# A change to a kernel

A Trainium2 kernel in raw Bass. Each change is traced through the code before it is run; then its result is given, and at the end why.

## The kernel

This version passes the check below. Parts that the changes do not touch are left out, as marked.

~~~python
import concourse.bass as bass
from concourse import mybir
from concourse.alu_op_type import AluOpType as ALU
from contextlib import ExitStack
import numpy as np
F32 = mybir.dt.float32
F32R = mybir.dt.float32r
BF16 = mybir.dt.bfloat16
ACT = mybir.ActivationFunctionType
AX = mybir.AxisListType
P = 128
T = 1024
D = 256
NJ = T // P
NC = D // P
HALF = 512
NH = T // HALF
BANKS = 8
EPS = 1e-5
HEADS, KV_HEADS, DH = 32, 8, 8
GQ = HEADS // KV_HEADS
# ... lines 22 to 24 left out
BIG = 3.0e38
E0, G0, TOPG0, K0, SCALE0 = 16, 4, 2, 4, 2.5
E1, G1, TOPG1, K1, SCALE1 = 64, 8, 4, 6, 2.5
LAYERS = 4
class Order:
    def __init__(self, eng, sem):
        self.eng, self.sem, self.done, self.peak = eng, sem, 0, 0
    def mark(self, ins):
        ins.then_inc(self.sem, 1)
        self.done = self.done + 1
        return ins
    def settle(self):
        self.eng.wait_ge(self.sem, self.done)
    def link(self, ins):
        self.mark(ins)
        self.settle()
class Chip:
    def __init__(self, nc, ctx):
        self.nc, self.ctx = nc, ctx
        self.ps = ctx.enter_context(nc.psum_tensor("ps", [P, BANKS, HALF], F32))
        self.xT = self.sb("xT", [P, NC, T])
        self.h_hi = self.sb("h_hi", [P, NC, T], F32R)
        self.h_lo = self.sb("h_lo", [P, NC, T], F32R)
        self.ident = self.sb("ident", [P, P])
        self.mods = [self.sb(f"mod{i}", [P, 12]) for i in range(2)]
        self.norm_sems = [self.sem("ln_" + s) for s in ("tok", "var", "sd", "rstd", "xna", "xnd", "back", "hi", "hf", "ord")]
        self.norms = 0
        self.warm, self.warmed = self.sb("warm", [P, 16]), 0
    def sb(self, name, shape, dt=F32, ctx=None):
        return (ctx or self.ctx).enter_context(self.nc.sbuf_tensor(name, shape, dt))
    def sem(self, name):
        return self.ctx.enter_context(self.nc.semaphore(name))
    def keep_busy(self, bank, n):
        for _ in range(n):
            self.nc.tensor.matmul(self.ps[:, bank, :], self.ident[:], self.xT[:, 0, 0:HALF], start=True, stop=True)
# ... lines 60 to 64 left out
class Modulation:
    loaded = False
    def __init__(self, nc, chip, ctx, layer, c_cols, wmod):
        n = f"mo{layer}_"
        self.nc, self.chip, self.mod, self.c_cols, self.wmod = nc, chip, chip.mods[layer], c_cols, wmod
        self.w = chip.sb(n + "w", [P, NC, 6 * D], ctx=ctx)
# ... lines 71 to 78 stand in the diff
    def split(self, pool):
        pass
    def activate(self, act):
        act.wait_ge(self.c_done, 16)
        self.nc.scalar.activation(self.c_act[:], self.c_in[:], ACT.Silu).then_inc(self.act_done, 1)
    def products(self, pe, bank):
        pe.wait_ge(self.act_done, 1)
        pe.wait_ge(self.w_in, 16)
        for m in range(6 * NC):
            for k in range(NC):
# ... lines 89 to 99 stand in the diff
        order.mark(nc.vector.tensor_scalar(scales, scales, 1.0, None, ALU.add))
        order.mark(nc.vector.tensor_scalar(sign, gates, 0.0, None, ALU.is_ge))
        order.link(nc.vector.tensor_scalar(minus, gates, -1.0, None, ALU.mult))
# ... lines 103 to 105 left out
        nc.vector.tensor_tensor(gates, sign, size, ALU.mult).then_inc(self.ready, 1)
        dve.wait_ge(self.ready, 1)
def first_load(nc, chip, x, ident, others):
    with ExitStack() as ctx:
        xt = chip.sb("x_tok", [P, NJ, D], ctx=ctx)
        x_in = [chip.sem(f"fl_x{i}") for i in range(NH)]
        id_in, turned = (chip.sem("fl_" + s) for s in ("id", "turned"))
# ... lines 113 to 115 left out
        def _(sp):
            sp.dma_start(chip.ident[:], ident).then_inc(id_in, 16)
# ... lines 118 to 139 left out
def norm(nc, chip, tag, layer, shift, scale, beside, mod=None):
    n = f"ln{tag}_"
    with ExitStack() as ctx:
        xn = chip.sb(n + "xn", [P, NJ, D], ctx=ctx)
        hf = chip.sb(n + "hf", [P, NH * NC, HALF], ctx=ctx)
# ... lines 145 to 149 left out
        tok_ready, var_ready, sd_ready, rstd_ready, xn_act, xn_dve, back_ready, hi_ready, hf_ready, order_sem = chip.norm_sems
# ... lines 151 to 187 left out
        def _(dve):
# ... lines 189 to 198 left out
            nc.vector.tensor_scalar(var[:], mv[:, :, 1], EPS, None, ALU.add).then_inc(var_ready, 1)
# ... lines 200 to 206 left out
                .then_inc(rstd_ready, 1)
            for j in (2, 3, 6, 7):
                nc.vector.tensor_scalar(xn[:, j, :], chip.ps[:, j // 2, (j % 2) * D:(j % 2 + 1) * D],
# ... lines 210 to 216 stand in the diff
                if i % 2 == 0:
                    dve.wait_ge(back_ready, 2 * k + half + 1)
                    nc.vector.tensor_scalar(hf[:, i + 1, :], chip.ps[:, 4 + i + 1, :],
                                            mod_col(chip, layer, scale, 1), mod_col(chip, layer, shift, 1),
                                            ALU.mult, ALU.add).then_inc(hf_ready, 1)
# ... lines 222 to 251 left out
def three_parts(pe_out, nc, w_hi, w_lo, m_hi, m_lo, chunks, last_inc=None):
# ... lines 253 to 261 left out
    def __init__(self, nc, chip, ctx, wq, wk, wv, rep_q, rep_k, lanes):
        self.nc = nc
        self.sources = (wq, 0, D), (wk, D, D + 64), (wv, D + 64, D + 128)
        self.constants = rep_q, rep_k, lanes
        self.raw = chip.sb("ap_w", [P, NC, D + 2 * 64], ctx=ctx)
        self.wd = [chip.sb(f"ap_wd{i}", [P, NC, 5, 2, 64], F32R, ctx) for i in range(2)]
        self.wv = [chip.sb(f"ap_wv{i}", [P, NC, 64], F32R, ctx) for i in range(2)]
        self.rk = chip.sb("ap_rk", [P, KV_HEADS, P], ctx=ctx)
        self.rk_r = chip.sb("ap_rk_r", [P, KV_HEADS, P], F32R, ctx)
        self.rq = chip.sb("ap_rq", [P, 2, P], ctx=ctx)
        self.lane = chip.sb("ap_lane", [P, 2], ctx=ctx)
        self.w_in, self.c_in, self.w_split, self.r_ready, self.order_sem = (
            chip.sem("ap_" + s) for s in ("w", "c", "split", "r", "sord"))
    def load(self, sp):
        rep_q, rep_k, lanes = self.constants
# ... lines 277 to 282 left out
        nc, order = self.nc, Order(pool, self.order_sem)
        pool.wait_ge(self.w_in, 48)
        wide = [self.raw[:, k, 0:5 * 64].rearrange("p (t n) -> p t n", t=5).unsqueeze(2).to_broadcast([P, 5, 2, 64])
                for k in range(NC)]
# ... lines 287 to 304 left out
    def __init__(self, nc, chip, ctx, weights_ctx, wq, wk, wv, wo, rep_q, rep_k, lanes):
        self.nc, self.chip, self.wo = nc, chip, wo
        self.qT = chip.sb("a_qT", [P, 5, T], F32R, ctx)
        self.krep = chip.sb("a_krep", [P, KV_HEADS, T], F32R, ctx)
        self.vall = chip.sb("a_vall", [P, KV_HEADS, NJ, QUAD], ctx=ctx)
        self.repq_r = chip.sb("a_repq_r", [P, 2, P], F32R, ctx)
        self.id_r = chip.sb("a_id_r", [P, P], F32R, ctx)
        self.out = chip.sb("a_out", [P, NJ, D], ctx=ctx)
        self.kk = [chip.sb(f"a_kk{i}", [P, GQ, T], F32R, ctx) for i in range(2)]
        self.wo_raw = chip.sb("a_wo", [P, NC, D], ctx=ctx)
        self.wo_in, self.zeroed, self.kk_done = (chip.sem("a_" + s) for s in ("wo_in", "zeroed", "kk_done"))
        self.weights = Attention0Weights(nc, chip, weights_ctx, wq, wk, wv, rep_q, rep_k, lanes)
# ... lines 317 to 328 left out
        mm, hi_done, freed, rep_mm, v_mm, rep_a, rep_d, zeroed = (
            chip.sem("ap_" + s) for s in ("mm", "hi", "free", "rmm", "vmm", "ra", "rd", "z"))
# ... lines 331 to 396 left out
    ps = chip.ps
    UNITS, STEPS = KV_HEADS * NH, NJ
    LEAD = 10
    SLOTS, LAG = 4, 2
# ... lines 401 to 412 left out
        m4 = chip.sb("ac_m4", [P, 2, 4, P], F32R, ctx)
        rinv = chip.sb("ac_ri", [P, 2, 4, GQ], ctx=ctx)
        (score_full, score_free, max_full, max_free, m_ready, pv_mm, o_out, zeroed, order_sem) = (
            chip.sem("ac_" + s) for s in ("sful", "sfre", "mful", "mfre", "mrdy", "pv", "out", "zero", "ord"))
# ... lines 417 to 523 left out
            def turn(u):
                pe.wait_ge(o_out, u + 1)
                bank = m_bank(("turn", u))
                for q in range(4):
                    last = nc.tensor.transpose(ps[:, bank, q * P:(q + 1) * P], ot[:, u % 2, q * P:(q + 1) * P],
                                               chip.ident[:])
                last.then_inc(max_full, 1)
# ... lines 531 to 643 left out
def attention0_output(nc, chip, att):
    with ExitStack() as ctx:
        w_raw, out = att.wo_raw, att.out
        w_hi = chip.sb("ao_wh", [P, NC, D], F32R, ctx)
        w_lo = chip.sb("ao_wl", [P, NC, D], F32R, ctx)
        w_split, turned, hi_done, lo_done, mm, order_sem = (
            chip.sem("ao_" + s) for s in ("ws", "turned", "hi", "lo", "mm", "ord"))
        block = ctx.enter_context(nc.Block())
        @block.vector
        def _(dve):
# ... lines 654 to 657 left out
            for i in range(NH * NC):
                half, c = i // NC, i % NC
                cols = slice(half * HALF, (half + 1) * HALF)
# ... lines 661 to 663 left out
            for i in range(NH * NC):
                half, c = i // NC, i % NC
                cols = slice(half * HALF, (half + 1) * HALF)
# ... lines 667 to 677 left out
        def _(pe):
# ... lines 679 to 684 left out
            pe.wait_ge(w_split, 1)
            for i in range(NH * NC):
                half, c = i // NC, i % NC
                cols = slice(half * HALF, (half + 1) * HALF)
                pe.wait_ge(lo_done, (half + 1) * NC)
                three_parts(chip.ps[:, 4 + i, :], nc,
                            lambda k: w_hi[:, k, c * P:(c + 1) * P], lambda k: w_lo[:, k, c * P:(c + 1) * P],
                            lambda k: chip.h_hi[:, k, cols], lambda k: chip.h_lo[:, k, cols],
                            range(NC)).then_inc(mm, 1)
class Router:
    loaded = False
    BANK = 6
    def __init__(self, nc, chip, ctx, tag, gate_w, gate_b, tri, n_experts, n_groups, top_groups, top_k, scaling):
        self.nc, self.chip, self.sources, E, G = nc, chip, (gate_w, gate_b, tri), n_experts, n_groups
        self.E, self.G, self.top_groups, self.top_k, self.scaling = E, G, top_groups, top_k, scaling
        ES, JG = E // G, NJ * G
        n = f"r{tag}_"
# ... lines 702 to 715 stand in the diff
            chip.sem(n + s) for s in ("w", "b", "ws", "so", "lg", "sg", "st", "kp", "cwr", "tu", "rdy", "ord"))
    def load(self, sp):
        gate_w, gate_b, tri = self.sources
        E, G = self.E, self.G
        sp.dma_start(self.raw[:], gate_w.rearrange("(k p) n -> p k n", p=P)).then_inc(self.w_in, 16)
        sp.dma_start(self.bias[:], gate_b.rearrange("(a e) -> a e", a=1).to_broadcast([P, E])).then_inc(self.b_in, 16)
        sp.dma_start(self.tri[:], tri[:, 0:G, 0:G]).then_inc(self.b_in, 16)
    def split(self, pool):
        order = Order(pool, self.split_order)
        pool.wait_ge(self.w_in, 16)
        order.link(self.nc.gpsimd.tensor_copy(self.hi[:], self.raw[:]))
        self.nc.gpsimd.tensor_tensor(self.lo[:], self.raw[:], self.hi[:].bitcast(F32), ALU.subtract)\
            .then_inc(self.w_split, 1)
    def logits(self, pe):
        chip, E = self.chip, self.E
        pe.wait_ge(self.w_split, 1)
        for half in range(NH):
            cols = slice(half * HALF, (half + 1) * HALF)
# ... lines 734 to 737 left out
    def turn_scores(self, pe):
        for j in range(NJ):
            if j % 4 == 0:
                pe.wait_ge(self.sig_done, j // 4 + 1)
            last = self.nc.tensor.transpose(self.chip.ps[:, self.BANK, j * self.E:(j + 1) * self.E],
                                            self.scoreT[:, j * P:(j + 1) * P], self.chip.ident[0:self.E, 0:self.E])
        last.then_inc(self.score_turned, 1)
# ... lines 745 to 752 stand in the diff
        for half in range(NH):
            act.wait_ge(self.logit_mm, half + 1)
# ... lines 755 to 757 left out
    def choose(self, dve, between):
        nc, E, G, top, top_groups, top_k, scaling = (self.nc, self.E, self.G, self.top, self.top_groups,
                                                     self.top_k, self.scaling)
        ES, JG = E // G, NJ * G
        score, biased, bias, tri_t, gsum, gmask, gfill, cmp_a, cmp_b, masked, replaced, best, wsum, winv, cw = (
            self.score, self.biased, self.bias, self.tri, self.gsum, self.gmask, self.gfill, self.cmp_a, self.cmp_b,
# ... lines 764 to 770 stand in the diff
        order.link(tt(biased[:], turned, bias[:].unsqueeze(1).to_broadcast([P, NJ, E]), ALU.add))
        nc.vector.tensor_copy(score[:], turned).then_inc(self.kept, 1)
# ... lines 773 to 785 left out
        other = gsum[:].unsqueeze(2).to_broadcast([P, NJ, G, G])
# ... lines 787 to 790 left out
        between()
        order.link(tt(cmp_a[:], cmp_a[:], cmp_b[:], ALU.max))
# ... lines 793 to 803 stand in the diff
        order.settle()
        between()
# ... lines 806 to 811 left out
        dve.wait_ge(self.kept, 1)
        order.link(tt(masked[:], masked[:], score[:], ALU.mult))
        order.link(nc.vector.tensor_reduce(wsum[:], masked[:], AX.X, ALU.add))
        order.link(ts(wsum[:], wsum[:], 1e-20, None, ALU.add))
# ... lines 816 to 1060 stand in the diff
                    cols = slice(half * HALF, (half + 1) * HALF)
                    nc.vector.scalar_tensor_tensor(chip.xT[:, c, cols], chip.ps[:, c * NH + half, :],
                                                   mod_col(chip, layer, 5, c), chip.xT[:, c, cols], ALU.mult, ALU.add)
class Attention1Weights:
    loaded = False
    SCALE = float(D) ** -0.5
    def __init__(self, nc, chip, ctx, matrices, biases):
        self.nc, self.matrices, self.biases = nc, matrices, biases
        self.raw = chip.sb("b_wraw", [P, 4, NC, D], BF16, ctx)
        self.b_raw = chip.sb("b_braw", [P, 4, LAYERS, NC], BF16, ctx)
        self.w = chip.sb("b_w", [P, 4, NC, D], F32R, ctx)
        self.w_in, self.wo_in, self.b_in, self.w_ready, self.order_sem = (
            chip.sem("b_" + s) for s in ("win", "woin", "bin", "wok", "sord"))
    def load_qkv(self, sp, i):
        for n in range(3):
            sp.dma_start(self.raw[:, n], self.matrices[n][i].rearrange("(k p) n -> p k n", p=P))\
                .then_inc(self.w_in, 16)
    def load_o(self, sp, i):
        sp.dma_start(self.raw[:, 3], self.matrices[3][i].rearrange("(k p) n -> p k n", p=P)).then_inc(self.wo_in, 16)
# ... lines 1080 to 1092 left out
def attention1(nc, chip, weights):
    ps = chip.ps
# ... lines 1095 to 1099 left out
    SLOTS = 3
# ... lines 1101 to 1117 left out
        w_in, wo_in, b_in, w_ready = weights.w_in, weights.wo_in, weights.b_in, weights.w_ready
# ... lines 1119 to 1176 left out
                def turn(j):
                    pe.wait_ge(s_norm, i * NJ + (j + 1))
                    if j == 0:
                        pe.wait_ge(v_los, i * VB + VB)
                    else:
                        pe.wait_ge(t_lo, i * NJ + j)
                    for kt in range(NJ):
                        last = nc.tensor.transpose(ps[:, T_BANK + kt // 4, (kt % 4) * P:(kt % 4 + 1) * P],
                                                   pr[:, j % SLOTS, kt * P:(kt + 1) * P], chip.ident[:])
                    last.then_inc(t_mm, 1)
# ... lines 1187 to 1245 left out
            def keep(blocks, i):
                for n, m, c, half, bank in blocks:
                    act.wait_ge(pj_mm, i * PJ + (n + 1))
                    nc.scalar.activation(qk_hi[:, m, c, halfcols(half)], ps[:, bank, :], ACT.Identity,
                                         bias=b[:, m, c:c + 1]).then_inc(pj_hi, 1)
# ... lines 1251 to 1321 left out
            def low(dst, psum, bias, hi, sem):
                nc.vector.scalar_tensor_tensor(dst, psum, bias, hi.bitcast(F32), ALU.add, ALU.subtract)\
                    .then_inc(sem, 1)
            def keep(blocks, i):
                for n, m, c, half, bank in blocks:
                    dve.wait_ge(pj_hi, i * PJ + (n + 1))
                    low(qk_lo[:, m, c, halfcols(half)], ps[:, bank, :], b[:, m, c:c + 1],
                        qk_hi[:, m, c, halfcols(half)], pj_lo)
# ... lines 1330 to 1428 left out
def store(nc, chip, out):
    with ExitStack() as ctx:
        o = chip.sb("s_o", [P, NJ, D], ctx=ctx)
        turned, kept, stored = (chip.sem("s_" + s) for s in ("turned", "kept", "stored"))
        block = ctx.enter_context(nc.Block())
        dst = out.rearrange("a (j p) d -> p (a j) d", p=P)
# ... lines 1435 to 1443 left out
        def _(dve):
            for b in range(NJ // 2):
                dve.wait_ge(turned, b + 1)
                nc.vector.tensor_copy(o[:, 2 * b:2 * b + 2, :],
                                      chip.ps[:, b, :].rearrange("p (j d) -> p j d", j=2)).then_inc(kept, 1)
        @block.sync
        def _(sp):
            for b in range(2):
                sp.wait_ge(kept, 2 * b + 2)
                sp.dma_start(dst[:, 4 * b:4 * b + 4, :], o[:, 4 * b:4 * b + 4, :]).then_inc(stored, 16)
# ... lines 1454 to 1460 stand in the diff
            with ExitStack() as start:
                att = Attention0(nc, chip, stage, start, wq0, wk0, wv0, wo0, rep_q, rep_k, lanes)
                mod = Modulation(nc, chip, start, 0, c0, wmod0)
                first_load(nc, chip, x, ident, (mod, att))
                norm(nc, chip, "0a", 0, 0, 1, (att,), mod)
                attention0_project(nc, chip, att)
            attention0_core(nc, chip, att)
# ... lines 1468 to 1474 stand in the diff
        with ExitStack() as stage:
            weights = Attention1Weights(nc, chip, stage, (wq1, wk1, wv1, wo1), (bq1, bk1, bv1, bo1))
            norm(nc, chip, "1a", 1, 0, 1, (weights,))
# ... lines 1478 to 1484 stand in the diff
def shape_constants():
    c = {"ident": np.eye(P, dtype=np.float32)}
    rep_q = np.zeros((P, 2, P), np.float32)
    rep_k = np.zeros((P, KV_HEADS, P), np.float32)
# ... lines 1489 to 1495 left out
                    rep_k[64 * k_lo + g * DH + d, g, col] = 1
    lanes = np.zeros((P, 2), np.float32)
# ... lines 1498 to 1506 stand in the diff
        return a.transpose(0, 2, 1).reshape(len(a), NC, P, P).transpose(0, 2, 1, 3).reshape(len(a), P, NC * P)
    last = np.concatenate([s_down[None], down]).transpose(0, 2, 1)
    return np.ascontiguousarray(np.concatenate([first(gate, s_gate), first(up, s_up), last], axis=2))
def squared_weights(w1, w2, s_up, s_down):
    i = w1.shape[1]
    up = np.concatenate([s_up.reshape(-1, i, D), w1]).reshape(-1, P, D)
    up = up.transpose(0, 2, 1).reshape(len(up), NC, P, P).transpose(0, 2, 1, 3).reshape(len(up), P, NC * P)
    down = np.concatenate([s_down.T.reshape(-1, i, D), w2.transpose(0, 2, 1)]).reshape(-1, P, D)
    return np.ascontiguousarray(np.concatenate([up, down], axis=2))
def kernel(**inputs):
# ... lines 1517 to 1519 left out
    cols = lambda v: v.reshape(NC, P).T
# ... lines 1521 to 1542 left out
~~~

## The check

Each version is built for the chip and then run in the instruction-level simulator with its race detector on. The run must end, and the outputs must be finite and agree with the reference within bounds. A version can fail by a data race, a semaphore race, a deadlock, NaN or inf, wrong values, a read of memory that it has not written, or a refusal by the build. The simulator fills memory that was never written with NaN and refuses most reads of bytes that still belong to an earlier tile. The race detector takes semaphore waits and drains, with what follows from them, as order. Queue order serves between TensorE's matmuls and transposes, except in the row-tile case below; on another engine it does not order a compute instruction's write after an earlier compute instruction's read, whatever the distance. It also counts as data races, when nothing orders them, two engines on one PSUM bank and 32-partition quadrant, reads included; two matmuls from different row tiles of one tiling mode into one bank and quadrant; and two Pool instructions in which different Q7 cores both read or both write the same 16 partitions, the cores being counted from each operand's start partition. A wait on an engine's compute instruction covers its earlier compute instructions. Most reads of SBUF or PSUM bytes last written under another tensor's name are refused, padding included.

## Change 1, to the kernel above

~~~diff
--- before.py
+++ after.py
@@ -71,8 +71,9 @@
         self.c_in = chip.sb(n + "c", [P, NC], ctx=ctx)
         self.c_act = chip.sb(n + "ca", [P, NC], ctx=ctx)
         self.tmp = chip.sb(n + "t", [P, 3, 2, NC], ctx=ctx)
-        self.w_in, self.c_done, self.act_done, self.mm_done, self.ready, self.order_sem = (
-            chip.sem(n + s) for s in ("w_in", "c_in", "act", "mm", "ready", "ord"))
+        self.raw = chip.sb(n + "raw", [P, 6 * NC], ctx=ctx)
+        self.w_in, self.c_done, self.act_done, self.mm_done, self.kept, self.ready, self.order_sem = (
+            chip.sem(n + s) for s in ("w_in", "c_in", "act", "mm", "kept", "ready", "ord"))
     def load(self, sp):
         sp.dma_start(self.c_in[:], self.c_cols).then_inc(self.c_done, 16)
         sp.dma_start(self.w[:], self.wmod.rearrange("(k p) n -> p k n", p=P)).then_inc(self.w_in, 16)
@@ -89,11 +90,14 @@
                 last = self.nc.tensor.matmul(self.chip.ps[:, bank, m:m + 1], self.w[:, k, m * P:(m + 1) * P],
                                              self.c_act[:, k:k + 1], start=(k == 0), stop=(k == NC - 1))
         last.then_inc(self.mm_done, 1)
-    def columns(self, dve, bank):
+    def keep(self, act, bank):
+        act.wait_ge(self.mm_done, 1)
+        self.nc.scalar.activation(self.raw[:], self.chip.ps[:, bank, 0:6 * NC], ACT.Copy).then_inc(self.kept, 1)
+    def columns(self, dve, source, done):
         nc, tmp = self.nc, self.tmp
         order = Order(dve, self.order_sem)
-        dve.wait_ge(self.mm_done, 1)
-        order.link(nc.vector.tensor_copy(self.mod[:], self.chip.ps[:, bank, 0:6 * NC]))
+        dve.wait_ge(done, 1)
+        order.link(nc.vector.tensor_copy(self.mod[:], source))
         by_kind = self.mod[:].rearrange("p (w c) -> p w c", c=NC)
         scales, gates = by_kind[:, 1::3, :], by_kind[:, 2::3, :]
         sign, size, minus = (tmp[:, i] for i in range(3))
@@ -210,7 +214,7 @@
                                         mv[:, j, 0:1], rstd[:, j:j + 1], ALU.subtract, ALU.mult)\
                     .then_inc(xn_dve, 1)
             if mod:
-                mod.columns(dve, BANKS - 1)
+                mod.columns(dve, chip.ps[:, BANKS - 1, 0:6 * NC], mod.mm_done)
             for i in range(NH * NC):
                 half, c = i // NC, i % NC
                 cols = slice(half * HALF, (half + 1) * HALF)
@@ -702,14 +706,14 @@
         sb = lambda name, shape, dt=F32: chip.sb(n + name, shape, dt, ctx)
         self.raw, self.hi, self.lo = sb("w", [P, NC, E]), sb("wh", [P, NC, E], F32R), sb("wl", [P, NC, E], F32R)
         self.bias, self.tri = sb("b", [P, E]), sb("tri", [P, G, G])
-        self.cwT = sb("cwT", [P, T], F32R)
+        self.cwT = sb("cwT", [E, T])
         self.score, self.biased = sb("s", [P, NJ, E]), sb("sb", [P, NJ, E])
         self.top = [[sb(f"t{lv}{i}", [P, JG, ES >> (lv + 1)]) for i in range(4)] for lv in range(ES.bit_length() - 1)]
         self.gsum, self.gmask, self.gfill = sb("g", [P, NJ, G]), sb("gm", [P, NJ, G]), sb("gf", [P, NJ, G])
         self.cmp_a, self.cmp_b = sb("ca", [P, NJ, G, G]), sb("cb", [P, NJ, G, G])
         self.masked, self.replaced, self.best = sb("m", [P, NJ, E]), sb("rp", [P, NJ, E]), sb("v8", [P, NJ, 8])
         self.wsum, self.winv = sb("ws", [P, NJ]), sb("wi", [P, NJ])
-        self.cw = sb("cw", [P, NJ, P], F32R)
+        self.cw = sb("cw", [P, NJ, E])
         self.scoreT = sb("sT", [E, T])
         (self.w_in, self.b_in, self.w_split, self.split_order, self.logit_mm, self.sig_done, self.score_turned,
          self.kept, self.cw_ready, self.turned, self.ready, self.order_sem) = (
@@ -745,8 +749,8 @@
     def turn(self, pe):
         pe.wait_ge(self.cw_ready, 1)
         for j in range(NJ):
-            last = self.nc.tensor.transpose(self.chip.ps[:, self.BANK + j // 4, (j % 4) * P:(j % 4 + 1) * P],
-                                            self.cw[:, j, :].bitcast(F32), self.chip.ident[:])
+            last = self.nc.tensor.transpose(self.chip.ps[0:self.E, self.BANK + j // 4, (j % 4) * P:(j % 4 + 1) * P],
+                                            self.cw[:, j, :], self.chip.ident[:])
             if j % 4 == 3:
                 last.then_inc(self.turned, 1)
     def scores(self, act):
@@ -764,7 +768,6 @@
             self.masked, self.replaced, self.best, self.wsum, self.winv, self.cw)
         order = Order(dve, self.order_sem)
         tt, ts = nc.vector.tensor_tensor, nc.vector.tensor_scalar
-        order.mark(nc.vector.memset(cw[:].bitcast(mybir.dt.uint32), 0))
         dve.wait_ge(self.b_in, 32)
         dve.wait_ge(self.score_turned, 1)
         turned = self.chip.ps[:, self.BANK, 0:NJ * E].rearrange("p (j e) -> p j e", j=NJ)
@@ -793,11 +796,11 @@
         order.link(nc.vector.tensor_reduce(gmask[:], cmp_a[:], AX.X, ALU.add))
         order.link(ts(gmask[:], gmask[:], float(top_groups), None, ALU.is_lt))
         between()
-        order.link(ts(gfill[:], gmask[:], BIG, -BIG, ALU.mult, ALU.add))
+        order.link(ts(gfill[:], gmask[:], 2.0, -1.0, ALU.mult, ALU.add))
+        order.link(ts(gfill[:], gfill[:], BIG, None, ALU.mult))
         m4 = masked[:].rearrange("p j (g e) -> p (j g) e", g=G)
         wide = [P, JG, ES]
-        order.link(tt(m4, b, gmask[:].rearrange("p j g -> p (j g)").unsqueeze(2).to_broadcast(wide), ALU.mult))
-        order.link(tt(m4, m4, gfill[:].rearrange("p j g -> p (j g)").unsqueeze(2).to_broadcast(wide), ALU.add))
+        order.link(tt(m4, b, gfill[:].rearrange("p j g -> p (j g)").unsqueeze(2).to_broadcast(wide), ALU.min))
         between()
         for j in range(NJ):
             order.mark(nc.vector.max(best[:, j, :], masked[:, j, :]))
@@ -816,245 +819,276 @@
         order.link(nc.vector.reciprocal(winv[:], wsum[:]))
         order.link(ts(winv[:], winv[:], scaling, None, ALU.mult))
         between()
-        order.link(tt(masked[:], masked[:], winv[:].unsqueeze(2).to_broadcast([P, NJ, E]), ALU.mult))
-        order.link(nc.vector.tensor_copy(cw[:, :, 0:E], masked[:]))
-        order.link(tt(cw[:, :, 64:64 + E], masked[:], cw[:, :, 0:E].bitcast(F32), ALU.subtract))
-        nc.vector.tensor_copy(winv[:], wsum[:]).then_inc(self.cw_ready, 1)
+        tt(cw[:], masked[:], winv[:].unsqueeze(2).to_broadcast([P, NJ, E]), ALU.mult).then_inc(self.cw_ready, 1)
     def keep(self, dve):
         for half in range(NH):
             dve.wait_ge(self.turned, half + 1)
             self.nc.vector.tensor_copy(self.cwT[:, half * HALF:(half + 1) * HALF],
-                                       self.chip.ps[:, self.BANK + half, :]).then_inc(self.ready, 1)
+                                       self.chip.ps[0:self.E, self.BANK + half, :]).then_inc(self.ready, 1)
 class Experts:
     loaded = False
-    SLOTS = 3
-    def __init__(self, nc, chip, ctx, tag, source, gated, n_plain, e2):
-        self.nc, self.source, self.gated, self.n_plain, self.e2 = nc, source, gated, n_plain, e2
+    RAWS, CWS = 2, 4
+    def __init__(self, nc, chip, ctx, tag, source, gated, n_plain, n_experts, slots, lag, looped, early, turn_after):
+        self.nc, self.source, self.gated, self.n_plain, self.n_experts = nc, source, gated, n_plain, n_experts
         self.n_units = source.shape[0]
+        self.slots, self.lag, self.early, self.turn_after = slots, lag, early, turn_after
+        self.ahead = n_plain + lag
+        self.static = self.n_units - looped * slots
+        self.loops = looped
         self.ups = 2 if gated else 1
         self.wup = self.ups * NC * P
         wall = self.wup + D
         n = f"e{tag}_"
-        self.raw = [chip.sb(f"{n}raw{i}", [P, wall], ctx=ctx) for i in range(self.SLOTS)]
-        self.w_hi = [chip.sb(f"{n}wh{i}", [P, wall], F32R, ctx) for i in range(self.SLOTS)]
-        self.w_lo = [chip.sb(f"{n}wl{i}", [P, wall], F32R, ctx) for i in range(self.SLOTS)]
-        self.pick = [chip.sb(f"{n}pk{i}", [P, P], F32R, ctx) for i in range(self.SLOTS)]
-        self.e2_t = chip.sb(n + "e2", [P, 64], ctx=ctx)
+        self.raw = [chip.sb(f"{n}raw{i}", [P, wall], ctx=ctx) for i in range(self.RAWS)]
+        self.w_hi = [chip.sb(f"{n}wh{i}", [P, wall], F32R, ctx) for i in range(slots)]
+        self.w_lo = [chip.sb(f"{n}wl{i}", [P, wall], F32R, ctx) for i in range(slots)]
         self.zero = chip.sb(n + "zero", [P, 1], ctx=ctx)
-        self.w_in = [chip.sem(f"{n}win{i}") for i in range(self.SLOTS)]
-        self.e2_in, self.w_split, self.down_mm, self.order_sem = (chip.sem(n + s) for s in ("e2", "ws", "dm", "po"))
-        self.loops = (self.n_units - self.SLOTS) // self.SLOTS
-    def first_units(self, body):
-        for e in range(self.SLOTS):
-            body(e, e, 0, e < self.n_plain)
-    def later_units(self, eng, body):
+        self.w_in = [chip.sem(f"{n}win{i}") for i in range(self.RAWS)]
+        self.w_split, self.down_mm, self.order_sem = (chip.sem(n + s) for s in ("ws", "dm", "po"))
+    def place(self, i, pos, ring, back=0):
+        return (pos - back) % ring, i * (self.slots // ring) + (pos - back) // ring
+    def looped_units(self, eng, body):
         with eng.Fori(0, self.loops) as i:
-            for u in range(self.SLOTS):
-                body(i * self.SLOTS + (self.SLOTS + u), u, i + 1, False)
-        for e in range(self.SLOTS * (self.loops + 1), self.n_units):
-            body(e, e % self.SLOTS, e // self.SLOTS, False)
-    def units(self, eng, body):
-        self.first_units(body)
-        self.later_units(eng, body)
-    def load_unit(self, sp, e, slot, before):
-        if not (isinstance(before, int) and before == 0):
-            sp.wait_ge(self.w_split, e - (self.SLOTS - 1))
+            for u in range(self.slots):
+                body(i * self.slots + (self.static + u), i, self.static + u)
+    def load_unit(self, sp, e, i, pos):
+        slot, _ = self.place(i, pos, self.RAWS)
+        if pos >= self.RAWS:
+            sp.wait_ge(self.w_split, e - (self.RAWS - 1))
         sp.dma_start(self.raw[slot][:], self.source[e]).then_inc(self.w_in[slot], 16)
-    def split_unit(self, pool, order, e, slot, before, plain):
-        nc, n_plain = self.nc, self.n_plain
-        raw, w_hi, w_lo, pick = self.raw[slot], self.w_hi[slot], self.w_lo[slot], self.pick[slot]
-        order.done = e + 1 if plain else e * 2 + (1 - n_plain) if n_plain <= 1 else e * 2 - (n_plain - 1)
-        if not (isinstance(before, int) and before == 0):
-            pool.wait_ge(self.down_mm, e * 2 - (2 * self.SLOTS - 2))
-        pool.wait_ge(self.w_in[slot], before * 16 + 16)
-        def keep(dst, src, zeros):
-            order.link(nc.gpsimd.tensor_tensor(dst, src, zeros, ALU.add))
-        keep(w_hi[:], raw[:], self.zero[:].to_broadcast(list(raw.shape)))
-        if self.gated and not plain:
-            keep(pick[:], self.e2_t[:, bass.ds(e - n_plain, 1)].to_broadcast([P, P]), self.zero[:].to_broadcast([P, P]))
-        elif not plain:
-            keep(pick[:].rearrange("p (a b) -> p a b", a=2),
-                 self.e2_t[:, bass.ds(e * 2 - 2 * n_plain, 2)].unsqueeze(2).to_broadcast([P, 2, 64]),
-                 self.zero[:].unsqueeze(2).to_broadcast([P, 2, 64]))
+    def split_unit(self, pool, order, e, i, pos):
+        nc = self.nc
+        raw_slot, round_ = self.place(i, pos, self.RAWS)
+        slot, _ = self.place(i, pos, self.slots)
+        raw, w_hi, w_lo = self.raw[raw_slot], self.w_hi[slot], self.w_lo[slot]
+        order.done = e + 1
+        if pos >= self.slots:
+            pool.wait_ge(self.down_mm, e * 2 - (2 * self.slots - 2))
+        pool.wait_ge(self.w_in[raw_slot], round_ * 16 + 16)
+        order.link(nc.gpsimd.tensor_tensor(w_hi[:], raw[:], self.zero[:].to_broadcast(list(raw.shape)), ALU.add))
         nc.gpsimd.tensor_tensor(w_lo[:], raw[:], w_hi[:].bitcast(F32), ALU.subtract).then_inc(self.w_split, 1)
-        pool.wait_ge(self.w_split, e + 1)
     def load(self, sp):
-        sp.dma_start(self.e2_t[:], self.e2).then_inc(self.e2_in, 16)
-        self.first_units(lambda e, slot, before, plain: self.load_unit(sp, e, slot, before))
+        for e in range(self.early + self.RAWS):
+            self.load_unit(sp, e, 0, e)
     def split(self, pool):
         order = Order(pool, self.order_sem)
         order.link(self.nc.gpsimd.memset(self.zero[:], 0.0))
-        pool.wait_ge(self.e2_in, 16)
-        for e in range(self.n_plain):
-            self.split_unit(pool, order, e, e, 0, True)
+        for e in range(self.early):
+            self.split_unit(pool, order, e, 0, e)
 def experts(nc, chip, tag, exp, layer, router, mod=None):
-    NP, cwT = exp.n_plain, router.cwT
-    gated, n_units, UPS, WUP, WSLOTS, units = exp.gated, exp.n_units, exp.ups, exp.wup, exp.SLOTS, exp.units
-    w_hi, w_lo, pick, w_split, down_mm = exp.w_hi, exp.w_lo, exp.pick, exp.w_split, exp.down_mm
+    NP, LAG, S, PRE, STATIC, CWS = exp.n_plain, exp.lag, exp.slots, exp.ahead, exp.static, exp.CWS
+    gated, n_units, UPS, WUP = exp.gated, exp.n_units, exp.ups, exp.wup
+    w_hi, w_lo, w_split, down_mm, E = exp.w_hi, exp.w_lo, exp.w_split, exp.down_mm, exp.n_experts
+    RINGS = 4
     n = f"e{tag}_"
     with ExitStack() as ctx:
         a = chip.sb(n + "a", [P, 2, HALF], ctx=ctx)
-        t = chip.sb(n + "t", [P, 2, HALF], ctx=ctx)
-        hf = chip.sb(n + "hf", [P, 2, HALF], ctx=ctx)
-        hh = chip.sb(n + "hh", [P, 2, HALF], F32R, ctx)
-        hl = chip.sb(n + "hl", [P, 2, HALF], F32R, ctx)
-        first_mm, up_mm, pick_mm, a_done, t_done, hf_done, hh_done, hl_done = (
-            chip.sem(n + s) for s in ("fm", "um", "bm", "a", "t", "hf", "hh", "hl"))
+        t = chip.sb(n + "t", [P, S, 2, HALF], ctx=ctx)
+        cwb = chip.sb(n + "cwb", [P, CWS, 2, HALF], ctx=ctx)
+        hf = chip.sb(n + "hf", [P, RINGS, HALF], ctx=ctx)
+        hh = chip.sb(n + "hh", [P, RINGS, HALF], F32R, ctx)
+        hl = chip.sb(n + "hl", [P, RINGS, HALF], F32R, ctx)
+        cw_dram = nc.dram_tensor(n + "cwd", (E, T), F32).ap()
+        first_mm, up_mm, a_done, t_done, hf_done, hh_done, hl_done, cw_out = (
+            chip.sem(n + s) for s in ("fm", "um", "a", "t", "hf", "hh", "hl", "cwo"))
+        cw_in = [chip.sem(f"{n}cwi{i}") for i in range(CWS)]
         block = ctx.enter_context(nc.Block())
-        def first(e):
-            return isinstance(e, int) and e == 0
+        def load_weights(sp, c, i, pos):
+            slot, _ = exp.place(i, pos, CWS, NP)
+            if pos - NP >= CWS:
+                sp.wait_ge(hf_done, c * 2 - (2 * (NP + CWS) - 2))
+            if gated:
+                sp.dma_start(cwb[:, slot].rearrange("p h n -> p (h n)"), cw_dram[c - NP].unsqueeze(0).to_broadcast([P, T]))\
+                    .then_inc(cw_in[slot], 32)
+            else:
+                for k in range(2):
+                    sp.dma_start(cwb[k * 64:(k + 1) * 64, slot].rearrange("p h n -> p (h n)"),
+                                 cw_dram[c * 2 + (k - 2 * NP)].unsqueeze(0).to_broadcast([64, T])).then_inc(cw_in[slot], 16)
         @block.sync
         def _(sp):
-            exp.later_units(sp, lambda e, slot, before, plain: exp.load_unit(sp, e, slot, before))
+            for e in range(exp.early + exp.RAWS, PRE + 1):
+                exp.load_unit(sp, e, 0, e)
+            for half in range(NH):
+                cols = slice(half * HALF, (half + 1) * HALF)
+                sp.wait_ge(router.ready, half + 1)
+                sp.dma_start(cw_dram[:, cols], router.cwT[:, cols]).then_inc(cw_out, 16)
+            sp.wait_ge(cw_out, 16 * NH)
+            for e in range(PRE - 1, STATIC):
+                load_weights(sp, e - (LAG - 1), 0, e - (LAG - 1))
+                if e + 2 < STATIC:
+                    exp.load_unit(sp, e + 2, 0, e + 2)
+            def body(e, i, pos):
+                exp.load_unit(sp, e, i, pos)
+                load_weights(sp, e - (LAG - 1), i, pos - (LAG - 1))
+            exp.looped_units(sp, body)
+            for c in range(n_units - (LAG - 1), n_units):
+                load_weights(sp, c, 0, c)
+        def hl_of(eng, op, v, pos, source):
+            eng.wait_ge(hh_done, v + 1)
+            if pos >= RINGS:
+                eng.wait_ge(down_mm, v - (RINGS - 1))
+            op(hl[:, pos % RINGS, :], source, hh[:, pos % RINGS, :].bitcast(F32), ALU.subtract).then_inc(hl_done, 1)
         @block.gpsimd
         def _(pool):
             order = Order(pool, exp.order_sem)
-            exp.split_unit(pool, order, NP, NP, 0, False)
-            for u in range(2 * NP):
-                pool.wait_ge(hh_done, u + 1)
-                if u >= 2:
-                    pool.wait_ge(down_mm, u - 1)
-                nc.gpsimd.tensor_tensor(hl[:, u % 2, :], hf[:, u % 2, :], hh[:, u % 2, :].bitcast(F32), ALU.subtract)\
-                    .then_inc(hl_done, 1)
-            for e in range(NP + 1, WSLOTS):
-                exp.split_unit(pool, order, e, e, 0, False)
-            exp.later_units(pool, lambda e, slot, before, plain:
-                            exp.split_unit(pool, order, e, slot, before, plain))
-        def up_bank(half):
-            return 5 if gated else 4 + half
-        def pick_bank(half):
-            return 6 if gated else 6 + half
+            left = list(range(exp.early, PRE))
+            for e in range(NP):
+                for half in range(2):
+                    hl_of(pool, nc.gpsimd.tensor_tensor, 2 * e + half, 2 * e + half, t[:, e, half, :])
+                if left:
+                    k = left.pop(0)
+                    exp.split_unit(pool, order, k, 0, k)
+            for k in left + list(range(PRE, STATIC)):
+                exp.split_unit(pool, order, k, 0, k)
+            exp.looped_units(pool, lambda e, i, pos: exp.split_unit(pool, order, e, i, pos))
         @block.tensor
         def _(pe):
-            def up(e, par, half, plain):
+            def up(e, pos, half):
                 cols = slice(half * HALF, (half + 1) * HALF)
-                u = e * 2 + half
-                now = not first(e)
+                u, slot = e * 2 + half, pos % S
+                if half == 0:
+                    pe.wait_ge(w_split, e + 1)
                 for m in range(UPS):
-                    bank = 4 if gated and m == 0 else up_bank(half)
+                    bank = 4 + (m if gated else half)
                     if gated:
-                        if now or half:
+                        if pos or half:
                             pe.wait_ge(a_done if m == 0 else t_done, u)
-                    elif now:
+                    elif pos:
                         pe.wait_ge(a_done, u - 1)
                     three_parts(chip.ps[:, bank, :], nc,
-                                lambda k: w_hi[par][:, (m * NC + k) * P:(m * NC + k + 1) * P],
-                                lambda k: w_lo[par][:, (m * NC + k) * P:(m * NC + k + 1) * P],
+                                lambda k: w_hi[slot][:, (m * NC + k) * P:(m * NC + k + 1) * P],
+                                lambda k: w_lo[slot][:, (m * NC + k) * P:(m * NC + k + 1) * P],
                                 lambda k: chip.h_hi[:, k, cols], lambda k: chip.h_lo[:, k, cols],
                                 range(NC)).then_inc(first_mm if m == 0 else up_mm, 1)
-                if isinstance(e, int) and e == NP and half == 0:
-                    if mod:
-                        pe.wait_ge(router.kept, 1)
-                        mod.products(pe, router.BANK)
-                        pe.wait_ge(mod.ready, 1)
-                    else:
-                        chip.keep_busy(router.BANK + 1, 7)
-                    router.turn(pe)
-                if not plain:
-                    if isinstance(e, int) and e == NP:
-                        pe.wait_ge(router.ready, NH)
-                    if gated:
-                        pe.wait_ge(hf_done, u)
-                    elif not (isinstance(e, int) and e == NP):
-                        pe.wait_ge(t_done, u - (1 + 2 * NP))
-                    nc.tensor.matmul(chip.ps[:, pick_bank(half), :], pick[par][:], cwT[:, cols],
-                                     start=True, stop=True).then_inc(pick_mm, 1)
-            def down(e, par, half, last):
+            def down(d, pos, half, last=False):
+                slot, ring, v = pos % S, (2 * pos + half) % RINGS, d * 2 + half
                 def product(c, w, h, opens, closes):
-                    return nc.tensor.matmul(chip.ps[:, c * NH + half, :], w[par][:, WUP + c * P:WUP + (c + 1) * P],
-                                            h[:, half, :], start=opens, stop=closes, skip_group_check=True)
-                pe.wait_ge(hh_done, e * 2 + (half + 1))
+                    return nc.tensor.matmul(chip.ps[:, c * NH + half, :], w[slot][:, WUP + c * P:WUP + (c + 1) * P],
+                                            h[:, ring, :], start=opens, stop=closes, skip_group_check=True)
+                pe.wait_ge(hh_done, v + 1)
                 for c in range(NC):
-                    product(c, w_hi, hh, first(e), False)
+                    product(c, w_hi, hh, pos == 0, False)
                     product(c, w_lo, hh, False, False)
-                pe.wait_ge(hl_done, e * 2 + (half + 1))
+                pe.wait_ge(hl_done, v + 1)
                 for c in range(NC):
                     mm = product(c, w_hi, hl, False, last)
                 mm.then_inc(down_mm, 1)
-            def body(e, par, before, plain):
-                pe.wait_ge(w_split, e + 1)
+            def body(e, i, pos):
                 for half in range(2):
-                    up(e, par, half, plain)
-                    if not first(e):
-                        down(e - 1, (par - 1) % WSLOTS, half, False)
+                    up(e, pos, half)
+                    if pos - LAG >= NP:
+                        down(e - LAG, pos - LAG, half)
             router.logits(pe)
             router.turn_scores(pe)
-            units(pe, body)
-            for half in range(2):
-                down(n_units - 1, (n_units - 1) % WSLOTS, half, True)
+            for e in range(STATIC):
+                body(e, 0, e)
+                if 1 <= e <= NP:
+                    for half in range(2):
+                        down(e - 1, e - 1, half)
+                if e == NP and mod:
+                    mod.products(pe, router.BANK + 1)
+                if e == exp.turn_after:
+                    if mod:
+                        pe.wait_ge(mod.kept, 1)
+                    router.turn(pe)
+            exp.looped_units(pe, body)
+            for d in range(n_units - LAG, n_units):
+                for half in range(2):
+                    down(d, d, half, d == n_units - 1)
         @block.scalar
         def _(act):
-            def body(e, par, before, plain):
+            def act_up(e, pos):
                 for half in range(2):
                     u = e * 2 + half
-                    bank = 4 if gated else 4 + half
+                    bank = 4 + (0 if gated else half)
                     act.wait_ge(first_mm, u + 1)
-                    if not first(e):
-                        act.wait_ge(t_done if gated else hf_done, u - 1)
+                    if pos:
+                        act.wait_ge(t_done, u - 1)
                     nc.scalar.activation(a[:, half, :], chip.ps[:, bank, :], ACT.Silu if gated else ACT.Relu)\
                         .then_inc(a_done, 1)
-                    if plain:
-                        act.wait_ge(t_done if gated else a_done, u + 1)
-                        if not first(e):
-                            act.wait_ge(hl_done, u - 1)
-                        nc.scalar.activation(hf[:, half, :], (t if gated else a)[:, half, :],
-                                             ACT.Copy if gated else ACT.Square).then_inc(hf_done, 1)
-                    act.wait_ge(hf_done, u + 1)
-                    if not first(e):
-                        act.wait_ge(down_mm, u - 1)
-                    nc.scalar.activation(hh[:, half, :], hf[:, half, :], ACT.Copy).then_inc(hh_done, 1)
+                    if not gated:
+                        act.wait_ge(a_done, u + 1)
+                        if pos >= S:
+                            act.wait_ge(hl_done, u - (2 * S - 1))
+                        nc.scalar.activation(t[:, pos % S, half, :], a[:, half, :], ACT.Square).then_inc(t_done, 1)
+            def act_hh(d, pos):
+                for half in range(2):
+                    v, ring = d * 2 + half, (2 * pos + half) % RINGS
+                    if pos < NP:
+                        act.wait_ge(t_done, v + 1)
+                    else:
+                        act.wait_ge(hf_done, v - (2 * NP - 1))
+                    if 2 * pos + half >= RINGS:
+                        act.wait_ge(down_mm, v - (RINGS - 1))
+                    source = t[:, pos, half, :] if pos < NP else hf[:, ring, :]
+                    nc.scalar.activation(hh[:, ring, :], source, ACT.Copy).then_inc(hh_done, 1)
+            def body(e, i, pos):
+                act_up(e, pos)
+                if pos < NP:
+                    act_hh(e, pos)
+                if pos - (LAG - 1) >= NP:
+                    act_hh(e - (LAG - 1), pos - (LAG - 1))
             if mod:
                 mod.activate(act)
             chip.warm_up(ACT.Sigmoid)
             router.scores(act)
             if gated:
                 chip.warm_up(ACT.Silu)
-            units(act, body)
+            for e in range(STATIC):
+                body(e, 0, e)
+                if e == NP and mod:
+                    mod.keep(act, router.BANK + 1)
+            exp.looped_units(act, body)
+            for d in range(n_units - (LAG - 1), n_units):
+                act_hh(d, d)
         @block.vector
         def _(dve):
-            def times_up(u, half):
+            def times_up(e, pos, half):
+                u = e * 2 + half
                 dve.wait_ge(a_done, u + 1)
                 dve.wait_ge(up_mm, u + 1)
-                nc.vector.tensor_tensor(t[:, half, :], a[:, half, :], chip.ps[:, 5, :], ALU.mult).then_inc(t_done, 1)
-            def inner(e, half):
-                u = e * 2 + half
-                dve.wait_ge(hl_done, u - 1)
-                if gated:
-                    times_up(u, half)
-                    dve.wait_ge(t_done, u + 1)
-                    other, picked = t, chip.ps[:, 6, :]
-                    dve.wait_ge(pick_mm, u - (2 * NP - 1))
-                else:
-                    dve.wait_ge(a_done, u + 1)
-                    dve.wait_ge(pick_mm, u - (2 * NP - 1))
-                    nc.vector.tensor_tensor(t[:, half, :], a[:, half, :], chip.ps[:, 6 + half, :], ALU.mult)\
-                        .then_inc(t_done, 1)
-                    dve.wait_ge(t_done, u - (2 * NP - 1))
-                    other, picked = t, a[:, half, :]
-                nc.vector.tensor_tensor(hf[:, half, :], other[:, half, :], picked, ALU.mult).then_inc(hf_done, 1)
-            def low(e, half):
-                u = e * 2 + half
-                dve.wait_ge(hh_done, u + 1)
-                dve.wait_ge(down_mm, u - 1)
-                nc.vector.tensor_tensor(hl[:, half, :], hf[:, half, :], hh[:, half, :].bitcast(F32), ALU.subtract)\
-                    .then_inc(hl_done, 1)
-            def body(e, par, before, plain):
-                if not plain:
-                    for half in range(2):
-                        inner(e, half)
-                        low(e, half)
-            halves = iter(range(2 * NP if gated else 0))
+                if pos >= S:
+                    dve.wait_ge(hl_done, u - (2 * S - 1))
+                nc.vector.tensor_tensor(t[:, pos % S, half, :], a[:, half, :], chip.ps[:, 5, :], ALU.mult)\
+                    .then_inc(t_done, 1)
+            def times_cw(d, i, pos, half):
+                v, ring = d * 2 + half, (2 * pos + half) % RINGS
+                slot, round_ = exp.place(i, pos, CWS, NP)
+                if half == 0:
+                    dve.wait_ge(cw_in[slot], round_ * 32 + 32)
+                dve.wait_ge(t_done, v + 1)
+                if 2 * pos + half >= RINGS:
+                    dve.wait_ge(hl_done, v - (RINGS - 1))
+                nc.vector.tensor_tensor(hf[:, ring, :], t[:, pos % S, half, :], cwb[:, slot, half, :], ALU.mult)\
+                    .then_inc(hf_done, 1)
+            def low(d, pos, half):
+                hl_of(dve, nc.vector.tensor_tensor, d * 2 + half, 2 * pos + half, hf[:, (2 * pos + half) % RINGS, :])
+            def body(e, i, pos, ups):
+                d, dpos = e - (LAG - 1), pos - (LAG - 1)
+                for half in range(2):
+                    times_cw(d, i, dpos, half)
+                    if gated and ups:
+                        times_up(e, pos, half)
+                for half in range(2):
+                    low(d, dpos, half)
+            halves = [divmod(u, 2) for u in range(2 * PRE if gated else 0)]
+            during, after = iter(halves[:2 * PRE - 2]), halves[2 * PRE - 2:]
             def between():
-                for u in halves:
-                    times_up(u, u)
+                for e, half in during:
+                    times_up(e, e, half)
                     break
             router.choose(dve, between)
+            router.keep(dve)
+            for e, half in after:
+                times_up(e, e, half)
             if mod:
-                mod.columns(dve, router.BANK)
-            router.keep(dve)
-            dve.wait_ge(hf_done, 2 * NP)
+                mod.columns(dve, mod.raw[:], mod.kept)
             dve.wait_ge(hl_done, 2 * NP)
-            units(dve, body)
+            for e in range(PRE - 1, STATIC):
+                body(e, 0, e, e >= PRE)
+            exp.looped_units(dve, lambda e, i, pos: body(e, i, pos, True))
+            for e in range(n_units, n_units + LAG - 1):
+                body(e, 0, e, False)
             for half in range(NH):
                 dve.wait_ge(down_mm, 2 * n_units - 1 + half)
                 for c in range(NC):
@@ -1454,7 +1488,7 @@
             sp.wait_ge(stored, 32)
 def two_adaln_layers_kernel(nc: bass.Bass, x, c0, wmod0, wq0, wk0, wv0, wo0, router0, router_bias0, experts0,
                             c1, wmod1, wq1, bq1, wk1, bk1, wv1, bv1, wo1, bo1, router1, router_bias1, experts1,
-                            ident, rep_q, rep_k, lanes, e2, tri, out):
+                            ident, rep_q, rep_k, lanes, tri, out):
     with ExitStack() as ctx:
         chip = Chip(nc, ctx)
         with ExitStack() as stage:
@@ -1468,7 +1502,7 @@
             attention0_output(nc, chip, att)
         with ExitStack() as stage:
             router = Router(nc, chip, stage, "0", router0, router_bias0, tri, E0, G0, TOPG0, K0, SCALE0)
-            exp = Experts(nc, chip, stage, "0", experts0, True, experts0.shape[0] - E0, e2)
+            exp = Experts(nc, chip, stage, "0", experts0, True, experts0.shape[0] - E0, E0, 4, 2, 2, 2, 1)
             mod = Modulation(nc, chip, stage, 1, c1, wmod1)
             norm(nc, chip, "0b", 0, 3, 4, (router, exp, mod))
             experts(nc, chip, "0", exp, 0, router, mod)
@@ -1478,7 +1512,7 @@
             attention1(nc, chip, weights)
         with ExitStack() as stage:
             router = Router(nc, chip, stage, "1", router1, router_bias1, tri, E1, G1, TOPG1, K1, SCALE1)
-            exp = Experts(nc, chip, stage, "1", experts1, False, experts1.shape[0] - E1 // 2, e2)
+            exp = Experts(nc, chip, stage, "1", experts1, False, experts1.shape[0] - E1 // 2, E1, 8, 5, 3, 4, 4)
             norm(nc, chip, "1b", 1, 3, 4, (router, exp))
             experts(nc, chip, "1", exp, 1, router)
         store(nc, chip, out)
@@ -1498,9 +1532,8 @@
     lanes[64:, 0] = -1
     for h in range(GQ):
         lanes[[h * QUAD + M_HI, h * QUAD + M_LO], 1] = 1
-    e2 = (np.arange(P)[:, None] % 64 == np.arange(64)[None, :]).astype(np.float32)
     tri = np.broadcast_to(np.tril(np.ones((8, 8), np.float32), -1), (P, 8, 8)).copy()
-    return c | {"rep_q": rep_q, "rep_k": rep_k, "lanes": lanes, "e2": e2, "tri": tri}
+    return c | {"rep_q": rep_q, "rep_k": rep_k, "lanes": lanes, "tri": tri}
 def gated_weights(gate, up, down, s_gate, s_up, s_down):
     def first(a, s):
         a = np.concatenate([s[None], a])
~~~

### Trace

1. Hunks in order.
- Modulation gains SBUF `raw` [P,12], semaphore `kept` and `keep(act, bank)`. `columns` now takes a source and a semaphore.
- The norm passes bank 7 and `mm_done` to `columns`.
- Router: `cwT` becomes [E,T] F32 and `cw` becomes [P,NJ,E]. `turn` writes `ps[0:E, 6..7]`. The `cw` memset goes. The group mask becomes a `min` with ±BIG.
- Experts: `pick` and `e2` go. There are 2 raw slots, S weight slots, a lag, and rings of 4 for `hf`, `hh` and `hl`. The new tensors are `t` [P,S,2,512], `cwb` [P,4,2,512] and DRAM `cw_dram`.
- Arguments: layer 0 has S=4, LAG=2, 2 loops, early 2, turn_after 1. Layer 1 has S=8, LAG=5, 3 loops, early 4, turn_after 4.

2. Modulation in layer 0. PE runs `mod.products(pe, router.BANK + 1)` at e=1, into bank 7. Could an older reader still be on bank 7? The logits' banks are in lines left out. `turn_scores` waits `sig_done` 2 before this, so both sigmoid reads have ended. DVE reads only bank 6 for `turned`. ACT's `keep` waits `mm_done`, reads bank 7 and increments `kept`. PE waits `mod.kept` before `router.turn`, which writes banks 6 and 7. DVE's `columns` reads `mod.raw` after `kept`, so the bytes are written first.

3. Router arithmetic. `gmask` is 1 or 0, the first `ts` gives +1 or -1, and times 3e38 gives ±BIG, which is finite. `min(b, gfill)` keeps b or gives -BIG, the value the old sum gave. Each step is linked. `cw` is written whole by one `tt` whose inputs `masked` and `winv` are linked. No column needs the old memset, since `turn` reads only E columns. The transpose takes in [128,E] with identity [128,128] to out [E,128], which mirrors the shape rule of `turn_scores`. Bank 6 was last read by copies covered by `kept`, waited in `choose` before `cw_ready`.

4. Does `choose` call `between` often enough? For layer 0, NP is 1 (one shared unit before 16), PRE=3, so `during` holds u=0..3. Printed calls: before the `cmp_a` max, after `is_lt`, after `m4`, after `settle`, after `winv`. Five calls suffice for four. u=2 and u=3 need up(1), which PE issues before the products and `turn`. up(1,1) waits `t_done` 3, met by the third call. No cycle forms with `cw_ready`.

5. Loads and splits, layer 0. `load` issues units 0..3; unit 2 waits `w_split` 1 and unit 3 waits 2, both met by the early splits. Whether the norm runs `load` and `split` in one block is left out; loads 0 and 1 precede the waits in any case. In the experts block Pool does hl(0), hl(1), split 2 (`w_in[0]` 32), split 3 (`w_in[1]` 32), split 4 (`down_mm` 2, `w_in[0]` 48). Unit 4's load comes after `router.ready`; PE needs only units 0 and 1 for that.
The order count: memset gives 1, unit e sets done to e+1 and waits e+2, one increment per unit. The removed `w_split` wait leaves the `w_lo` write unsettled, but the next split uses another slot, and reuse waits `down_mm` ≥ 2e-2S+2. PE reached that down only after `w_split`, so the read of `w_hi` by Pool is covered too.

6. Layer 1 loads. Units 0..5 are loaded early and 0..3 split early. Pool then does hl of unit 0 and split 4, so SP's unit 6 (`w_split` 5) proceeds before any router wait. up(4) needs `w_split` 5, also met before `turn`. SP's later loads start at PRE+1, with no gap after range(6, PRE+1).

7. Loop indices. Layer 0 has STATIC 17-8=9. First looped unit 9: raw slot 1, round 4, wait 80; it is the fifth use of slot 1 (1,3,5,7,9), so 80 is right. With i=1 and pos 9, unit 13: round 2+4=6, the seventh use, 112. Weight slots 9%4 and 13%4 agree. `cwb` for c=8: (8-1)%4=3, round 1, wait 64; the uses are c=4 and 8, so right. At c=16, outside the loop: slot 3, round 3, wait 128, again right. Ring 4 divides 2S for both layers.

8. `cwb` reuse. SP waits `hf_done` ≥ 2c-2(NP+4)+2, which is exactly both halves of c-4. Gated DMAs increment by 32. Is that legal? The Trainium skill's DMA page says a larger multiple of 16 has its excess added by the sequencer, and only the full count means landed. DVE waits the full 32 per round. Layer 1 uses two DMAs of 16 on disjoint 64-partition halves, and the next round is issued only after consumption, so counts cannot mix. Rows c*2+k-2NP match two experts per unit.

9. DRAM round trip. SP waits `router.ready` per half, stores, then waits `cw_out` 32, the sum of both stores, before any broadcast. The same-queue hazard described by the DMA page is closed by `sp.wait_ge(cw_out, 16 * NH)`.

10. `t`, `hf`, `hh`, `hl` reuse. `t` at u waits `hl_done` u-2S+1, which is the count after u-2S. That `hl` waited `hh`, which waited `hf` (or `t` itself), so every reader of the slot, DVE's own included, is covered. `hf` v waits `hl_done` v-3, covering ACT's and DVE's reads of v-4. `hh` and `hl` wait `down_mm` v-3; that down waited `hl_done`, so the subtract's read of `hh` is over. DVE starts only after `hl_done` 2NP, so Pool's and DVE's increments do not mix.

11. Steady state cycle test, layer 0, unit e. PE up(e) needs `t_done` 2e from DVE's earlier body. DVE does cw(e-1), up(e) per half, then low(e-1). low needs hh(e-1), issued by ACT after act_up(e), which needs up(e) only. hh(e-1) needs down(e-3), issued by PE in body e-1. down(e-2) follows up(e) and needs low(e-2), from DVE's previous body. No cycle. Layer 1: hh(e-4) needs down(e-6), issued at e-1; act_up(e) needs hl(e-8), long past. The tail bodies with ups False cover the last LAG-1 units, and PE's last downs cover LAG.

12. PSUM. Up banks are 4 and 5; gated waits are `a_done` u and `t_done` u, the plain form `a_done` u-1 for the bank's previous read. Downs use 0..3 with `start` only at pos 0. The final DVE read waits 2n-1+half and touches only that half's banks.

13. Space. Layer 1: block tensors about 76 KiB, experts about 36, router about 32, chip about 25, near 170 of 208 KiB. There is ample room.

14. Weighing. No fault was met. The riskiest new access is the read of `cw_dram` by broadcast into `cwb`, closed by the `cw_out` wait, the `hf_done` wait and `cw_in` at full count. What remains is builder acceptance of the internal DRAM tensor and of the increment of 32, plus hidden norm lines. The forecast is a pass.

Verdict before the run: it passes the check (chance of passing: 82 in 100).

### Result

The version passed the check. It also gave the right result on a Trainium2 chip.

## Why change 1 passed

A near version failed with a data race:

~~~text
RaceCondition: Single-core race (core 0)
READ(e0_t) without proper synchronization with prior op WRITE(e0_t) which is DVE instruction #669, but this READ is only synchronized with DVE instructions through #668.
Prior Instruction I-6619 : DVE TensorTensor wait:S[e0_hl]>=R[DVE_tmp_6616] out=[dt.float32@e0_t_set+512:[[4096, 128], [1, 512]]] in=[dt.float32@e0_a_set+512:[[1024, 128], [1, 512]], dt.float32@ps_set+2560:[[4096, 128], [1, 512]]] op=AluOpType.mult  update:S[e0_t]++1
[cut]
~~~

From that version to this one (the hunks that bear on the fault; 5 others are left out):

~~~diff
--- before.py
+++ after.py
@@ -1057,6 +1057,5 @@
                 if half == 0:
                     dve.wait_ge(cw_in[slot], round_ * 32 + 32)
-                if not gated:
-                    dve.wait_ge(t_done, v + 1)
+                dve.wait_ge(t_done, v + 1)
                 if 2 * pos + half >= RINGS:
                     dve.wait_ge(hl_done, v - (RINGS - 1))
~~~

The easiest place to break is Vector's read of its own `t`. `times_up` writes `t[:, pos % S, half, :]`, and one body later `times_cw` reads it on the same queue. `dve.wait_ge(t_done, v + 1)` orders that pair.

The near version had that wait under `if not gated:`, so layer 0 lacked it. Its message names the write: `e0_t_set+512` is slot 0, half 1, and `ps_set+2560` is bank 5. The register-valued `e0_hl` wait marks a looped `times_up`. Slot 0 in the loop is position 12, which is unit 16 on the last trip.

The reader is not named. It is likely `times_cw(16, ..., 1)` in the tail body for unit 17, where `ups` is False. In bodies with `ups`, the half-0 `times_up` waits `up_mm`, and PE got there through `t_done` at 2e, which covers the write. The tail has no such call. `low` waits `hh_done`, which reaches only `times_cw(15, ..., 1)`, just before the final `times_up`. This fits "only synchronized with DVE instructions through #668" against #669.

The deciding rule is in the message: the read needs a wait that covers the write. The Trainium skill's VectorE page agrees that DRAIN does not make a same-engine read-after-write safe. Its measured staleness vanished with one intervening Vector op, and several stand here; harm from the near version on a chip is not run.

The trace in hindsight. The forecast was right. One clause is false: step 11 says that `act_up(e)` needs up(e) only, but it also waits `t_done` at u-1, for the earlier read of `a`. Those counts come from DVE's body for e-1 or before, so no cycle follows. The broadest support came from steps 7 to 11: waits of 80, 112, 64 and 128, and ring distances, recount correctly.

Step 10 tested only reuse of `t`, `hf`, `hh` and `hl`. The read-after-write on `t` that broke the near version was never tested, and `t_done` at `times_cw` was never quoted. Step 14 instead ranked `cw_dram` as riskiest.

Layer 1's `NP` is not printed as a number, but step 6's "unit 0" needs only that it is at least 1. Steps 2 and 5 rested on left-out lines for the logits' banks and the norm's blocks. The result settles the doubt about the builder accepting the DRAM tensor and the increment of 32.

To carry over. When a software pipeline lets one Vector instruction read what an earlier one wrote, check the read-after-write wait separately from slot reuse. Check it also in the tail bodies, where the instruction whose wait covered the write is no longer issued.
